# A change to a kernel

A Trainium2 kernel in raw Bass. Each change is traced through the code before it is run; then its result is given, and at the end why.

## The inputs

The reference program's inputs, by name, type and shape:

~~~text
L0_attn_x: float32 [8, 256, 128]
L0_attn_w_qkv: float32 [384, 128]
L0_attn_w_out: float32 [128, 128]
L0_ffn_router_w: float32 [128, 8]
L0_ffn_w_in: float32 [8, 128, 128]
L0_ffn_b_in: float32 [8, 128]
L0_ffn_w_out: float32 [8, 128, 128]
L0_ffn_b_out: float32 [8, 128]
~~~

## The kernel

This version passes the check below. Parts that the changes do not touch are left out, as marked.

~~~python
import concourse.bass as bass
from concourse import mybir
from contextlib import ExitStack
F32 = mybir.dt.float32
F32R = mybir.dt.float32r
BF16 = mybir.dt.bfloat16
ALU = mybir.AluOpType
ACT = mybir.ActivationFunctionType
X_AXIS = mybir.AxisListType.X
P = 128
B = 8
T = 256
E = 128
H = 16
D = E // H
NX = 8
PARTS = 3
PRODUCTS = ((0, 1), (0, 0), (0, 2), (1, 0), (1, 1), (2, 0))
ROWS = len(PRODUCTS) * D
KROWS = ROWS + PARTS
GB = 32
PAIRS = H // 2
QUADS = H // 4
TILES = B * T // P
CH = 512
CT = CH // P
NCH = B * T // CH
VW = 32
SCALE = 1.0 / float(D) ** 0.5
EPS = 1e-5
LOAD_WARM_UP = 8
MASKED = -(2.0 ** 100)
TWO_BF16_ONES = 1.0019378662109375
STACKS = 4
PICKED = 4
TURN_MAX, VALUES, S2, PV = 8, 12, 11, 15
COPY_O, TURN_O, TURN_ATTN, PROJECT_OUT, TURN_X1, LOGITS = 22, 23, 25, 26, 30, 31
PROJECT_QK = -14
LAST_S1, LAST_S2 = 8 * B - 1, 8 * B - 1 + S2
SCORE_JOBS = {0: (False, 0), 1: (True, 0), 2: (True, 2), 4: (False, 4), 5: (True, 4), 6: (True, 6)}
JOBS = 2 * len(SCORE_JOBS)
FIRST_TWICE = LAST_S1 + 2 - S2 + (LAST_S1 - S2) % 2
def batch_at(slot, offset):
    b, r = divmod(slot - offset, 8)
    return b if r == 0 and 0 <= b < B else None
def pair_at(slot):
    n = slot - S2
    return divmod(n, PAIRS) if 0 <= n < B * PAIRS else None
def quad_at(slot):
    n, r = divmod(slot - PV, 2)
    return divmod(n, QUADS) if r == 0 and 0 <= n < B * QUADS else None
def jobs_at(slot):
    b, r = divmod(slot, 8)
    if b >= B or r not in SCORE_JOBS:
        return None
    second, pair = SCORE_JOBS[r]
    return b, second, pair, b * JOBS + 2 * list(SCORE_JOBS).index(r)
def attention_moe(nc, x_t, x, wqkv_t, wout_t, router_w, w_in, b_in_t, w_out, b_out, out):
    scratch = nc.dram_tensor("scratch", [2, 2, ROWS, 2, PAIRS * T], BF16, kind="Internal").ap()
    with ExitStack() as ctx:
        def sb(name, shape, dt=F32):
            return ctx.enter_context(nc.sbuf_tensor(name, shape, dt))
        def sem(name):
            return ctx.enter_context(nc.semaphore(name))
        score_banks = ctx.enter_context(nc.psum_tensor("score_banks", [P, 3, 512], F32))
        score_bank = [score_banks[:, i, :] for i in range(3)]
        st = ctx.enter_context(nc.psum_tensor("st", [P, 2, 512], F32))
        o_bank = ctx.enter_context(nc.psum_tensor("o_bank", [P, 512], F32))
        misc = [ctx.enter_context(nc.psum_tensor(f"misc{i}", [P, 512], F32)) for i in range(2)]
        hid_bank = [score_bank[2], score_bank[0]]
        y_bank = [score_bank[1], st[:, 0, :], st[:, 1, :], o_bank[:, :]]
        gate_bank, bias_bank = misc
        ident = sb("ident", [P, P])
        ident_bf = sb("ident_bf", [P, P], BF16)
        minus_bf = sb("minus_bf", [P, P], BF16)
        edges = sb("edges", [P, 3, 64], BF16)
        idle_rows = sb("idle_rows", [P, CH], BF16)
        half_power = sb("half_power", [P, CT])
        wqkv_sb = sb("wqkv_sb", [P, 3 * E])
        wout_sb = sb("wout_sb", [P, E])
        router_sb = sb("router_sb", [P, NX])
        b_in_sb = sb("b_in_sb", [P, NX])
        b_out_rows = sb("b_out_rows", [PARTS * GB, E])
        b_out_rest = sb("b_out_rest", [PARTS * GB, E])
        b_out_part = sb("b_out_part", [PARTS * GB, E], BF16)
        b_out_stack = sb("b_out_stack", [PARTS * GB, E], BF16)
        w_in_sb = sb("w_in_sb", [P, NX, P])
# ... lines 88 to 148 left out
        v_padded = sem("v_padded")
        scores_ready, maxima = sem("scores_ready"), sem("maxima")
        max_rested, max_split = sem("max_rested"), sem("max_split")
        max_turned, max_copied = sem("max_turned"), sem("max_copied")
# ... lines 153 to 170 left out
        def pair_banks(n):
            return score_banks[:, 0:2, :] if n >= FIRST_TWICE and n % 2 == 0 else st
        block = ctx.enter_context(nc.Block())
        EARLY, LATE = slice(0, TILES // 2), slice(TILES // 2, TILES)
        def upper_half(ap):
            return ap.bitcast(BF16)[:, :, :, :, 1::2]
        picked_columns = ident_bf[:, :].rearrange("p (d r n) -> p n r d", d=D, r=2)[:, 0:PICKED, :, :]
        def pick_places(operand, part, a):
            return pick[:, operand, part, :, :].rearrange("p n (r c) -> p n r c", r=2)[:, :, :, a * D:(a + 1) * D]
        def picking_bank(n):
            return (st[:, 0, :], st[:, 1, :], o_bank[:, :])[n % 3]
        def max_stacks_in(b):
            return b // STACKS + (b % STACKS > 0)
        def stacks_in(b):
            return b // STACKS + (b % STACKS > 0)
        def projection_bank(b):
            return misc[1] if b == 1 else misc[0]
        @block.sync
        def _(sp):
            def copies(b, operand, part):
                places = [c for c, product in enumerate(PRODUCTS) if product[operand] == part]
                step = places[1] - places[0]
                at = scratch.offset + ((b % 2 * 2 + operand) * len(PRODUCTS) + places[0]) * E * T
                sp.dma_start(bass.AP(scratch.tensor, at, [[T, P], [step * E * T, len(places)], [1, T]]),
                             parts[b % 2][:, part, operand, :].unsqueeze(1).to_broadcast([P, len(places), T])).then_inc(scratch_written[b % 2], 16)
            def write_parts(b):
                if b >= 2:
                    if b == 2:
                        sp.wait_ge(first_stacked, 64)
                        sp.wait_ge(picked, PICKED)
                    else:
                        sp.wait_ge(stacked[(b - 2) % STACKS], 64 * stacks_in(b - 2))
                sp.wait_ge(part_top, b + 1)
                copies(b, 0, 0)
                copies(b, 1, 0)
                sp.wait_ge(part_mid, b + 1)
                copies(b, 0, 1)
                copies(b, 1, 1)
                sp.wait_ge(part_low, b + 1)
                q_at, k_at = PRODUCTS.index((2, 0)), len(PRODUCTS) + PRODUCTS.index((0, 2))
                at = scratch.offset + (b % 2 * 2 * len(PRODUCTS) + q_at) * E * T
                sp.dma_start(bass.AP(scratch.tensor, at, [[T, P], [(k_at - q_at) * E * T, 2], [1, T]]),
                             parts[b % 2][:, 2, :, :]).then_inc(scratch_written[b % 2], 16)
            def stack_first():
                pairs = slice(PICKED, PAIRS)
                for i, operand in enumerate((qs, ks)):
                    for r in range(2):
                        sp.dma_start(operand[0][64 * r:64 * r + ROWS, pairs, :],
                                     scratch[0, i, :, r, :].rearrange("a (n t) -> a n t", n=PAIRS)[:, pairs, :]).then_inc(first_stacked, 16)
            def load_columns(i):
                cols = slice(2 * i * T, (2 * i + 2) * T)
                sp.dma_start(x_t_sb[:, cols], x_t[:, cols]).then_inc(x_t_loaded[1 + i], 16)
            def load_rows(i):
                tiles = slice(4 * i, 4 * i + 4)
                sp.dma_start(x_sb[:, tiles, :], x.rearrange("(n p) e -> p n e", p=P)[:, tiles, :]).then_inc(x_loaded[i], 16)
            def stack(b):
                sp.wait_ge(scratch_written[b % 2], 80 * (b // 2 + 1))
                if b >= STACKS:
                    sp.wait_ge(st_ready, PAIRS * (b - STACKS + 1))
                for i, operand in enumerate((qs, ks)):
                    for r in range(2):
                        sp.dma_start(operand[b % STACKS][64 * r:64 * r + ROWS, :, :],
                                     scratch[b % 2, i, :, r, :].rearrange("a (n t) -> a n t", n=PAIRS)).then_inc(stacked[b % STACKS], 16)
            def stack_max(b):
                sp.wait_ge(max_copied, b + 1)
                for r in range(2):
                    sp.dma_start(qs[b % STACKS][64 * r + ROWS:64 * r + KROWS, :, :],
                                 max_t[b % 2][64 * r:64 * r + PARTS * PAIRS, :]).then_inc(max_stacked[b % STACKS], 16)
            sp.dma_start(wqkv_sb[:, :], wqkv_t).then_inc(qkv_w_loaded, 16)
            sp.dma_start(x_t_sb[:, 0:T], x_t[:, 0:T]).then_inc(x_t_loaded[0], 16)
            sp.dma_start(x_t_sb[:, T:2 * T], x_t[:, T:2 * T]).then_inc(x_t_loaded[1], 16)
            load_columns(1)
            sp.wait_ge(b_out_zeroed, 1)
            for i in range(PARTS):
                sp.dma_start(b_out_rows[i * GB:i * GB + PARTS * NX, :],
                             bass.AP(b_out.tensor, b_out.offset, [[0, PARTS], [E, NX], [1, E]])).then_inc(b_out_loaded, 16)
            write_parts(0)
            write_parts(1)
            sp.wait_ge(ones_ready, 1)
            sp.wait_ge(scratch_written[0], 80)
            stack_first()
            sp.wait_ge(ones_ready, 2)
            stack(1)
            sp.wait_ge(ones_late, 2)
            for slot in range(LAST_S1 + 2):
                b = batch_at(slot, TURN_MAX)
                if b:
                    stack_max(b)
                b = batch_at(slot, PROJECT_QK + 2)
                if b is not None:
                    write_parts(b)
                b = batch_at(slot, PROJECT_QK + 3)
                if b is not None:
                    stack(b)
                if slot == 9:
                    load_columns(2)
                    sp.dma_start(wout_sb[:, :], wout_t).then_inc(out_w_loaded, 16)
                    sp.dma_start(router_sb[:, :], router_w).then_inc(router_loaded, 16)
                    sp.dma_start(b_in_sb[:, :], b_in_t).then_inc(moe_w_loaded, 16)
                if slot == 25:
                    load_columns(3)
                if slot in (14, 30, 46, 54):
                    load_rows((14, 30, 46, 54).index(slot))
                if slot == 38:
                    sp.dma_start(w_in_sb[:, :, :], w_in.rearrange("e d h -> d e h")).then_inc(moe_w_loaded, 16)
                if slot == 51:
                    sp.dma_start(w_out_sb[:, :, :], w_out.rearrange("e h d -> h e d")).then_inc(moe_w_loaded, 16)
            for c in range(NCH):
                for half in range(2):
                    sp.wait_ge(y_normed, c * CT + 2 * half + 2)
                    at = c * CH + half * (CH // 2)
                    sp.dma_start(out[at:at + CH // 2, :].rearrange("(n p) e -> p n e", p=P),
                                 y_sb[:, 2 * half:2 * half + 2, :]).then_inc(stored[half], 16)
            for half in range(2):
                sp.wait_ge(stored[half], NCH * 16)
        @block.gpsimd
        def _(pool):
            pool.memset(b_out_rows[:, :], 0.0).then_inc(b_out_zeroed, 1)
            for m in (ident, ident_bf, minus_bf):
                pool.memset(m[:, :], 0.0).then_inc(base_ready, 1)
            pool.memset(edges[:, 0:2, :], 0.0).then_inc(base_ready, 1)
            pool.memset(edges[:, 2, :], MASKED).then_inc(base_ready, 1)
            pool.memset(half_power[:, :], -0.5).then_inc(half_ready, 1)
            pool.wait_ge(base_ready, 5)
            for m, one in ((minus_bf, -1.0), (ident_bf, 1.0)):
                pool.affine_select(out=m[:, :], in_=m[:, :], compare_op=ALU.not_equal, fill=one, base=0,
                                   pattern=[[-1, P]], channel_multiplier=1).then_inc(consts_ready, 1)
            for lo in (0, 64):
                pool.wait_ge(consts_ready, 2 + lo // 32)
                before, after = edges[lo:lo + 64, 0, :], edges[lo:lo + 64, 1, :]
                pool.affine_select(out=before, in_=before, compare_op=ALU.is_gt, fill=MASKED, base=0,
                                   pattern=[[1, 64]], channel_multiplier=-1).then_inc(consts_ready, 1)
                pool.affine_select(out=after, in_=after, compare_op=ALU.is_ge, fill=MASKED, base=0,
                                   pattern=[[-1, 64]], channel_multiplier=1).then_inc(consts_ready, 1)
            pool.wait_ge(consts_ready, 6)
            pool.affine_select(out=ident[:, :], in_=ident[:, :], compare_op=ALU.not_equal, fill=1.0, base=0,
                               pattern=[[-1, P]], channel_multiplier=1).then_inc(consts_ready, 1)
            for par in range(2):
                pool.memset(v_sb[par][:, :, :, :], 0.0).then_inc(v_zeroed, 1)
            pool.wait_ge(v_zeroed, 2)
            for par in range(2):
                for kt in range(2):
                    for s in range(2):
                        ones = v_sb[par][:, kt, :, :].rearrange("p (t s j) c -> p t s j c", t=2, s=2)[:, :, s, :, (D + 1) * s + D]
                        pool.memset(ones, 1.0).then_inc(v_ones, 1)
            for e in range(NX):
                pool.memset(rank_w[:, :, e:e + 1], float(NX - e)).then_inc(rank_ready, 1)
            pool.memset(gate_parts[:, :, :, :], 0.0).then_inc(gate_pad, 1)
            def stack_b_out():
                pool.wait_ge(b_out_loaded, 16 * PARTS)
                pool.tensor_copy(b_out_part[:, :], b_out_rows[:, :]).then_inc(b_out_steps, 1)
                pool.wait_ge(b_out_steps, 1)
                pool.tensor_tensor(b_out_rest[:, :], b_out_rows[:, :], b_out_part[:, :], ALU.subtract).then_inc(b_out_steps, 1)
                pool.tensor_copy(b_out_stack[0:GB, :], b_out_rows[0:GB, :]).then_inc(b_out_steps, 1)
                pool.wait_ge(b_out_steps, 3)
                pool.tensor_copy(b_out_part[:, :], b_out_rest[:, :]).then_inc(b_out_steps, 1)
                pool.wait_ge(b_out_steps, 4)
                pool.tensor_copy(b_out_stack[GB:2 * GB, :], b_out_rest[GB:2 * GB, :]).then_inc(b_out_steps, 1)
                pool.wait_ge(b_out_steps, 5)
                pool.tensor_tensor(b_out_stack[2 * GB:3 * GB, :], b_out_rest[2 * GB:3 * GB, :], b_out_part[2 * GB:3 * GB, :],
                                   ALU.subtract).then_inc(b_out_steps, 1)
                pool.wait_ge(b_out_steps, 6)
            def split_gates(c):
                def block(a):
                    return gate_parts[:, :, :, a * NX:(a + 1) * NX]
                def thrice(ap):
                    return ap.unsqueeze(2).to_broadcast([P, CT, PARTS, NX])
                own = gate[:, c * CT:(c + 1) * CT, :]
                pool.wait_ge(gate_done, 1 + c // 2)
                if c:
                    pool.wait_ge(gate_turned, c)
                pool.tensor_copy(block(0), thrice(own)).then_inc(gate_split, 1)
                pool.wait_ge(gate_split, c * 4 + 1)
                pool.tensor_tensor(gate_rest[:, :, :], own, gate_parts[:, :, 0, 0:NX], ALU.subtract).then_inc(gate_split, 1)
                pool.wait_ge(gate_split, c * 4 + 2)
                pool.tensor_copy(block(1), thrice(gate_rest[:, :, :])).then_inc(gate_split, 1)
                pool.wait_ge(gate_split, c * 4 + 3)
                pool.tensor_tensor(block(2), thrice(gate_rest[:, :, :]), block(1), ALU.subtract).then_inc(gate_split, 1)
            def first_deviation(b):
                pool.wait_ge(moments_done, 2 * b + 2)
                if b:
                    pool.wait_ge(x1_done, 2 * b)
                pool.tensor_scalar(var_eps[:, :], moments[:, :, 1], EPS, None, ALU.add).then_inc(eps_added, 1)
                pool.wait_ge(eps_added, b + 1)
                pool.tensor_tensor(rstd[:, :], var_eps[:, :], half_power[:, 0:2], ALU.pow).then_inc(rstd_done, 1)
            def mask_probs(b, g):
                pool.wait_ge(exp_done, PAIRS * b + 2 * g + 2)
                own, other = probs[g][:, 0:3:2, :, :], probs[g][:, 1, :, :]
                pool.affine_select(out=own, in_=own, compare_op=ALU.is_ge, fill=0.0, base=0,
                                   pattern=[[0, 2], [0, 4], [1, P]], channel_multiplier=-1).then_inc(masked, 1)
                pool.affine_select(out=other, in_=other, compare_op=ALU.is_gt, fill=0.0, base=0,
                                   pattern=[[0, 4], [-1, P]], channel_multiplier=1).then_inc(masked, 1)
            stack_b_out()
            for i in range(2, STACKS):
                pool.memset(ks[i], 1.0).then_inc(ones_late, 1)
            pool.wait_ge(half_ready, 1)
            for slot in range(LAST_S2 + 2):
                b = batch_at(slot, PROJECT_OUT + 1)
                if b is not None:
                    first_deviation(b)
                n = quad_at(slot + PV - S2 - 2)
                if n is not None:
                    mask_probs(*n)
            pool.wait_ge(gate_pad, 1)
            split_gates(0)
            first_deviation(B - 1)
            def second_deviation(c):
                for half in range(2):
                    two = slice(2 * half, 2 * half + 2)
                    pool.wait_ge(moments2_done, c * CT + 2 * half + 2)
                    pool.tensor_scalar(var2[:, two], moments2[:, two, 1], EPS, None, ALU.add).then_inc(eps2_added, 1)
                    pool.wait_ge(eps2_added, c * 2 + half + 1)
                    pool.tensor_tensor(rstd2[:, two], var2[:, two], half_power[:, two], ALU.pow).then_inc(rstd2_done, 1)
            for c in range(NCH):
                if c + 1 < NCH:
                    split_gates(c + 1)
                second_deviation(c)
        @block.scalar
        def _(act):
            def exponentials(b, p):
                g = p // 2
                if p % 2 == 0 and b:
                    act.wait_ge(pv_done, QUADS * (b - 1) + g + 1)
                act.wait_ge(st_ready, PAIRS * b + p + 1)
                two = slice(2 * (p % 2), 2 * (p % 2) + 2)
                nc.scalar.activation(probs[g][:, :, two, :].rearrange("p k j c -> p j k c"),
                                     pair_banks(PAIRS * b + p)[:, :, 0:3 * P].rearrange("p j (k c) -> p j k c", k=3), ACT.Exp, scale=SCALE).then_inc(exp_done, 1)
            def take_top(b):
                act.wait_ge(qk_projected, b + 1)
                if b >= 2:
                    act.wait_ge(scratch_written[b % 2], 80 * (b // 2))
                nc.scalar.activation(parts[b % 2][:, 0, :, :], projection_bank(b)[:, :].rearrange("p (a t) -> p a t", a=2), ACT.Copy).then_inc(part_top, 1)
            def take_middle(b):
                act.wait_ge(part_rest, b + 1)
                nc.scalar.activation(parts[b % 2][:, 1, :, :], projection_bank(b)[:, :].rearrange("p (a t) -> p a t", a=2), ACT.Copy).then_inc(part_mid, 1)
            def copy_max(b):
                act.wait_ge(max_turned, b + 1)
                if b == 2:
                    act.wait_ge(st_ready, PAIRS)
                elif b > 2:
                    act.wait_ge(max_stacked[(b - 2) % STACKS], 32 * max_stacks_in(b - 2))
                nc.scalar.activation(max_t[b % 2][:, :], misc[0][:, :].bitcast(BF16)[:, 0:T], ACT.Copy).then_inc(max_copied, 1)
            def pad_v(b):
                act.wait_ge(v_projected, b + 1)
                if b >= 2:
                    act.wait_ge(pv_done, QUADS * (b - 1))
                else:
                    act.wait_ge(v_ones, 8)
                for kt in range(2):
                    for s in range(2):
                        dst = v_sb[b % 2][:, kt, :, (D + 1) * s:(D + 1) * s + D].rearrange("p (t s j) c -> p t s j c", t=2, s=2)[:, :, s, :, :]
                        src = misc[1][:, kt * E:(kt + 1) * E].rearrange("p (t s j c) -> p t s j c", t=2, s=2, j=4)[:, :, s, :, :]
                        nc.scalar.activation(dst, src, ACT.Copy).then_inc(v_padded, 1)
            def copy_output(b):
                act.wait_ge(pv_done, QUADS * (b + 1))
                if b:
                    act.wait_ge(o_turned, b)
                nc.scalar.activation(o_t[:, :, :], o_bank[:, :].rearrange("p (t q) -> p t q", t=2), ACT.Copy).then_inc(o_copied, 1)
            def copy_attention(b):
                act.wait_ge(attn_turned, b + 1)
                if b:
                    act.wait_ge(projected, b)
                nc.scalar.activation(attn_t[:, :], misc[0][:, 0:T], ACT.Copy).then_inc(attn_copied, 1)
            def copy_x1(b):
                act.wait_ge(x1_turned, b + 1)
                if b:
                    act.wait_ge(x1_lo_done, b)
                    act.wait_ge(logits_ready, b)
                nc.scalar.activation(x1_t[:, :], misc[0][:, 0:T], ACT.Copy).then_inc(x1_copied, 1)
            def copy_logits(b):
                act.wait_ge(logits_ready, b + 1)
                nc.scalar.activation(logits[:, 2 * b:2 * b + 2, :],
                                     misc[0][:, 0:2 * NX].rearrange("p (n e) -> p n e", n=2), ACT.Copy).then_inc(logits_copied, 1)
            def route_exponentials(tiles, k):
                act.wait_ge(route_shifted, k)
                nc.scalar.activation(route[1][:, tiles, :], route[0][:, tiles, :], ACT.Exp).then_inc(route_exp, 1)
            def fill_picks():
                act.wait_ge(pick_zeroed, 1)
                act.wait_ge(consts_ready, 2)
                for a, (part, _) in enumerate(PRODUCTS):
                    nc.scalar.activation(pick_places(0, part, a), picked_columns, ACT.Copy).then_inc(picks_ready, 1)
            def take_even(n):
                act.wait_ge(picked, n + 1)
                nc.scalar.activation(stacks[0][0:ROWS, :, n, :], picking_bank(n)[0:ROWS, :].rearrange("p (o t) -> p o t", o=2), ACT.Copy).then_inc(even_stacked, 1)
# ... lines 455 to 459 left out
            for n in range(PICKED):
                take_even(n)
            for slot in range(LAST_S2 + 1):
                n = pair_at(slot)
                if n is not None:
                    exponentials(*n)
                for offset, piece in ((TURN_MAX, copy_max), (TURN_ATTN, copy_attention), (PROJECT_QK, take_top), (PROJECT_QK + 1, take_middle),
                                      (VALUES, pad_v), (COPY_O, copy_output), (TURN_X1, copy_x1), (LOGITS, copy_logits)):
                    b = batch_at(slot, offset)
                    if b is not None:
                        piece(b)
                if slot == LAST_S1 + 3:
                    route_exponentials(EARLY, 1)
            def gelu(c, e):
                n = c * NX + e
                act.wait_ge(hid_ready, n + 1)
                if n >= 2:
                    act.wait_ge(y_ready, n - 1)
                nc.scalar.activation(hid[e % 2][:, :], hid_bank[e % 2], ACT.Gelu_apprx_tanh,
                                     bias=b_in_sb[:, e:e + 1]).then_inc(gelu_done, 1)
            def copy_gates(c):
                act.wait_ge(gate_turned, c + 1)
                if c:
                    act.wait_ge(bias_ready, c)
                nc.scalar.activation(gate_t[:, :], gate_bank[0:PARTS * GB, :].bitcast(BF16)[:, 0:CH], ACT.Copy).then_inc(gate_copied, 1)
            def second_norm(c, n):
                if n == 0:
                    act.wait_ge(shift2_ready, c + 1)
                if n % 2 == 0 and c:
                    act.wait_ge(stored[n // 2], c * 16)
                nc.scalar.activation(y_sb[:, n, :], x1[:, c * CT + n, :], ACT.Identity, bias=shift2[:, n:n + 1], scale=rstd2[:, n:n + 1]).then_inc(y_normed, 1)
# ... lines 491 to 523 left out
        def _(dve):
            links = 0
            def link(ins, meanwhile=None):
                nonlocal links
                links += 1
                ins.then_inc(routing, 1)
                if meanwhile:
                    meanwhile()
                dve.wait_ge(routing, links)
            def route_shift(tiles, last):
                wide = row_stat[0][:, tiles].unsqueeze(2).to_broadcast([P, TILES // 2, NX])
                dve.wait_ge(logits_copied, last + 1)
                link(nc.vector.tensor_reduce(row_stat[0][:, tiles], logits[:, tiles, :], X_AXIS, ALU.max))
                nc.vector.tensor_tensor(route[0][:, tiles, :], logits[:, tiles, :], wide, ALU.subtract).then_inc(route_shifted, 1)
            def choose(tiles, k, stage, meanwhile=None):
                def wide(ap):
                    return ap[:, tiles].unsqueeze(2).to_broadcast([P, TILES // 2, NX])
                def first_largest(p, one_hot):
                    r4 = route[4][:, tiles, :]
                    link(nc.vector.tensor_reduce(row_stat[3][:, tiles], p, X_AXIS, ALU.max), meanwhile)
                    link(nc.vector.tensor_tensor(r4, p, wide(row_stat[3]), ALU.is_equal), meanwhile)
                    link(nc.vector.tensor_tensor(r4, r4, rank_w[:, tiles, :], ALU.mult), meanwhile)
                    link(nc.vector.tensor_reduce(row_stat[4][:, tiles], r4, X_AXIS, ALU.max), meanwhile)
                    link(nc.vector.tensor_tensor(one_hot, r4, wide(row_stat[4]), ALU.is_equal), meanwhile)
# ... lines 548 to 563 left out
            def take_low(b):
                p = parts[b % 2]
                dve.wait_ge(part_mid, b + 1)
                nc.vector.tensor_tensor(p[:, 2, :, :], projection_bank(b)[:, :].rearrange("p (a t) -> p a t", a=2), p[:, 1, :, :],
                                        ALU.subtract).then_inc(part_low, 1)
            def take_maxima(b, second, pair, job):
                top = max_parts[b % 2][:, :, :, 0, :]
                if job % JOBS == 0 and b >= 2:
                    dve.wait_ge(max_turned, b - 1)
                for r in range(2):
                    dve.wait_ge(scores_ready, job + r + 1)
                    bank = score_bank[(job + r) % 3]
                    if second:
                        nc.vector.tensor_reduce(top[:, 1, r, pair:pair + 2], bank[:, 0:384].rearrange("p (h c) -> p h c", h=2),
                                                X_AXIS, ALU.max, negate=True).then_inc(maxima, 1)
                    else:
                        nc.vector.tensor_reduce(top[:, 0, r, pair:pair + 4], bank[:, :].rearrange("p (h c) -> p h c", h=4),
                                                X_AXIS, ALU.max, negate=True).then_inc(maxima, 1)
            def split_max(b):
                part = max_parts[b % 2]
                upper = upper_half(part[:, :, :, :, :])
                dve.wait_ge(maxima, JOBS * (b + 1))
                nc.vector.tensor_tensor(part[:, :, :, 1, :], part[:, :, :, 0, :], upper[:, :, :, 0, :], ALU.subtract).then_inc(max_rested, 1)
                dve.wait_ge(max_rested, b + 1)
                nc.vector.tensor_tensor(part[:, :, :, 2, :], part[:, :, :, 1, :], upper[:, :, :, 1, :], ALU.subtract).then_inc(max_split, 1)
# ... lines 589 to 603 left out
            def first_residual(b):
                dve.wait_ge(projected, b + 1)
                dve.wait_ge(x_loaded[b // 2], 16)
                if b:
                    dve.wait_ge(x1_done, 2 * b)
                nc.vector.tensor_tensor(resid[:, :, :], misc[1][:, 0:T].rearrange("p (n e) -> p n e", n=2),
                                        x_sb[:, 2 * b:2 * b + 2, :], ALU.add).then_inc(resid_done, 1)
            def first_stats(b):
                dve.wait_ge(resid_done, b + 1)
                for n in range(2):
                    nc.vector.bn_stats(stats[:, n, :], resid[:, n, :]).then_inc(stats_done, 1)
            def first_moments(b):
                dve.wait_ge(stats_done, 2 * b + 2)
                for n in range(2):
                    nc.vector.bn_aggr(moments[:, n, :], stats[:, n, :]).then_inc(moments_done, 1)
            def first_norm(b):
                dve.wait_ge(rstd_done, b + 1)
                for n in range(2):
                    nc.vector.tensor_scalar(x1[:, 2 * b + n, :], resid[:, n, :], moments[:, n, 0:1], rstd[:, n:n + 1],
                                            ALU.subtract, ALU.mult).then_inc(x1_done, 1)
            def split_x1(b):
                cols = slice(b * T, (b + 1) * T)
                dve.wait_ge(x1_copied, b + 1)
                nc.vector.tensor_copy(x1_hi[:, cols], x1_t[:, :]).then_inc(x1_hi_done, 1)
                dve.wait_ge(x1_hi_done, b + 1)
                nc.vector.tensor_tensor(x1_lo[:, cols], x1_t[:, :], x1_hi[:, cols].bitcast(F32), ALU.subtract).then_inc(x1_lo_done, 1)
            def split_weights():
                dve.wait_ge(moe_w_loaded, 16 * 3)
                nc.vector.tensor_copy(w_in_hi[:, :, :], w_in_sb[:, :, :]).then_inc(w_hi_done, 1)
                dve.wait_ge(w_hi_done, 1)
                nc.vector.tensor_tensor(w_in_lo[:, :, :], w_in_sb[:, :, :], w_in_hi[:, :, :].bitcast(F32), ALU.subtract).then_inc(w_lo_done, 1)
            def ones_below(i):
                nc.vector.memset(ks[i].rearrange("p n t -> p (n t)").bitcast(F32), TWO_BF16_ONES).then_inc(ones_ready, 1)
# ... lines 637 to 647 left out
            def take_odd(n):
                dve.wait_ge(picked, n + 1)
                nc.vector.tensor_copy(stacks[0][64:64 + ROWS, :, n, :], picking_bank(n)[64:64 + ROWS, :].rearrange("p (o t) -> p o t", o=2)).then_inc(odd_stacked, 1)
            nc.vector.memset(idle_rows[:, :], 0.0).then_inc(idle_zeroed, 1)
            nc.vector.memset(pick[:, :, :, :, :].rearrange("p o a n c -> p (o a n c)").bitcast(F32), 0.0).then_inc(pick_zeroed, 1)
            ones_below(0)
# ... lines 654 to 660 left out
            for n in range(PICKED):
                take_odd(n)
            for slot in range(LAST_S2 + 1):
                b = batch_at(slot, TURN_O + 1)
                if b is not None:
                    normalise(b)
                b = batch_at(slot, PROJECT_OUT + 1)
                if b is not None:
                    first_stats(b)
                    first_moments(b)
                b = batch_at(slot, TURN_X1 - 1)
                if b is not None:
                    first_norm(b)
                n = jobs_at(slot)
                if n is not None:
                    take_maxima(*n)
                b = batch_at(slot, TURN_MAX - 1)
                if b is not None:
                    split_max(b)
                b = batch_at(slot, PROJECT_OUT)
                if b is not None:
                    first_residual(b)
                b = batch_at(slot, PROJECT_QK + 1)
                if b is not None:
                    take_low(b)
                b = batch_at(slot, TURN_X1 + 1)
                if b is not None:
                    split_x1(b)
                if slot == LAST_S1 + 2:
                    split_weights()
                if slot == LAST_S1 + 1:
                    route_shift(EARLY, B // 2 - 1)
                if slot > LAST_S1 + 3 and slot <= LAST_S1 + 7:
                    choose(EARLY, 1, slot - LAST_S1 - 4)
            def token_rows(c, n):
                return x1[:, c * CT + n, :]
            def add_share(c, e, n):
                nc.vector.scalar_tensor_tensor(token_rows(c, n), y_bank[e % 4][:, n * E:(n + 1) * E], gate[:, c * CT + n, e:e + 1],
                                               token_rows(c, n), ALU.mult, ALU.add).then_inc(y_added, 1)
            def add_tile(c, e, n):
                if n == 0:
                    dve.wait_ge(y_ready, c * NX + e + 1)
                if e == NX - 2:
                    if n == 0:
                        dve.wait_ge(bias_added, c + 1)
                elif e:
                    dve.wait_ge(y_added, c * (NX * CT) + (e - 1) * CT + n + 1)
                add_share(c, e, n)
            def add_expert(c, e):
                for n in range(CT):
                    add_tile(c, e, n)
# ... lines 712 to 722 left out
            def add_bias(c):
                dve.wait_ge(bias_ready, c + 1)
                dve.wait_ge(y_added, c * (NX * CT) + (NX - 2) * CT)
                rows = x1[:, c * CT:(c + 1) * CT, :]
                nc.vector.tensor_tensor(rows, bias_bank[:, :].rearrange("p (n e) -> p n e", n=CT), rows, ALU.add).then_inc(bias_added, 1)
            def second_stats(c, half):
                dve.wait_ge(y_added, c * (NX * CT) + (NX - 1) * CT + 2 * half + 2)
                for n in (2 * half, 2 * half + 1):
                    nc.vector.bn_stats(stats2[:, n, :], token_rows(c, n)).then_inc(stats2_done, 1)
            def second_moments(c, half):
                dve.wait_ge(stats2_done, c * CT + 2 * half + 2)
                for n in (2 * half, 2 * half + 1):
                    nc.vector.bn_aggr(moments2[:, n, :], stats2[:, n, :]).then_inc(moments2_done, 1)
            def second_norm(c, half):
                dve.wait_ge(rstd2_done, c * 2 + half + 1)
                dve.wait_ge(stored[half], c * 16)
                for n in (2 * half, 2 * half + 1):
                    nc.vector.tensor_scalar(y_sb[:, n, :], token_rows(c, n), moments2[:, n, 0:1], rstd2[:, n:n + 1],
                                            ALU.subtract, ALU.mult).then_inc(y_normed, 1)
            def second_shift(c):
                dve.wait_ge(rstd2_done, c * 2 + 2)
                nc.vector.scalar_tensor_tensor(shift2[:, :], moments2[:, :, 0], -1.0, rstd2[:, :], ALU.mult, ALU.mult).then_inc(shift2_ready, 1)
            first_stats(B - 2)
            first_moments(B - 2)
            first_norm(B - 2)
            add_expert(0, 0)
            split_x1(B - 2)
            add_expert(0, 1)
            normalise(B - 1)
            add_expert(0, 2)
            add_expert(0, 3)
            first_residual(B - 1)
            first_stats(B - 1)
            first_moments(B - 1)
            add_expert(0, 4)
            first_norm(B - 1)
            add_expert(0, 5)
            add_bias(0)
            add_expert(0, 6)
            add_last_expert(0)
            add_expert(1, 0)
            second_shift(0)
            split_x1(B - 1)
            add_expert(1, 1)
            route_shift(LATE, B - 1)
            add_expert(1, 2)
            add_expert(1, 3)
            shares = iter([(e, n) for e in range(4, NX - 2) for n in range(CT)])
            for stage in range(4):
                choose(LATE, 2, stage, lambda: stage < 2 and add_tile(1, *next(shares)))
            for e, n in shares:
                add_tile(1, e, n)
            add_bias(1)
            add_expert(1, NX - 2)
            dve.wait_ge(y_normed, CT)
            add_last_expert(1)
            for c in range(2, NCH):
                add_expert(c, 0)
                second_shift(c - 1)
                for e in range(1, NX - 2):
                    add_expert(c, e)
                add_bias(c)
                add_expert(c, NX - 2)
                dve.wait_ge(y_normed, c * CT)
                add_last_expert(c)
            second_norm(NCH - 1, 0)
            second_norm(NCH - 1, 1)
        @block.tensor
        def _(pe):
            mm = nc.tensor.matmul
            def keep_warm(count):
                for _ in range(count):
                    mm(o_bank[:, :], idle_rows[:, 0:P], idle_rows[:, :], start=True, stop=True)
            def project_qk(b):
                bank = projection_bank(b)
                for a in range(2):
                    last = mm(bank[:, a * T:(a + 1) * T], wqkv_sb[:, a * E:(a + 1) * E], x_t_sb[:, b * T:(b + 1) * T],
                              start=a == 0, stop=a == 1, skip_group_check=True)
                last.then_inc(qk_projected, 1)
            def subtract_top(b):
                pe.wait_ge(part_top, b + 1)
                mm(projection_bank(b)[:, :], minus_bf[:, :], parts[b % 2][:, 0, :, :], start=False, stop=True, skip_group_check=True).then_inc(part_rest, 1)
            def project_v(b):
                if b == 1:
                    pe.wait_ge(v_padded, 4)
                elif b:
                    pe.wait_ge(resid_done, b - 1)
                for kt in range(2):
                    at = b * T + kt * P
                    last = mm(misc[1][:, kt * E:(kt + 1) * E], x_t_sb[:, at:at + P], wqkv_sb[:, 2 * E:3 * E], start=True, stop=True)
                last.then_inc(v_projected, 1)
            def scores(b, second, pair, job):
                q, k = qs[b % STACKS], ks[b % STACKS]
                heads, width = (2, 192) if second else (4, P)
                if job == 0:
                    pe.wait_ge(even_stacked, PICKED)
                    pe.wait_ge(odd_stacked, PICKED)
                if job == JOBS // 2:
                    pe.wait_ge(first_stacked, 64)
                if b and job % JOBS == 0:
                    pe.wait_ge(stacked[b % STACKS], 64 * stacks_in(b))
                for r in range(2):
                    if job + r >= 3:
                        pe.wait_ge(maxima, job + r - 2)
                    bank = score_bank[(job + r) % 3][:, 0:heads * width].rearrange("p (h c) -> p h c", h=heads)
                    rows = slice(64 * r, 64 * r + 64)
                    for half in range(2):
                        cols = slice(64 * half, 64 * half + 64)
                        if second:
                            at = bank[cols, :, :].rearrange("p h (a c) -> p h a c", a=3)[:, :, 0:3:2, :]
                            mask = edges[rows, 0:2, :].unsqueeze(1).to_broadcast([64, heads, 2, 64])
                        elif half:
                            at = bank[cols, :, 64:P]
                            mask = edges[rows, 1, :].unsqueeze(1).to_broadcast([64, heads, 64])
                        else:
                            at = bank[cols, :, :]
                            mask = edges[rows, 1:3, :].rearrange("p a c -> p (a c)").unsqueeze(1).to_broadcast([64, heads, P])
                        mm(at, ident_bf[rows, 64 * r:64 * r + 64], mask, start=True, stop=True)
                for i in range(heads):
                    for r in range(2):
                        rows = slice(64 * r, 64 * r + ROWS)
                        bank = score_bank[(job + r) % 3]
                        for half in range(2):
                            lo = 64 * half
                            if second:
                                keys, queries = slice(lo, lo + 192), slice(P + lo, P + lo + 64)
                            else:
                                keys, queries = slice(0, 64 + lo), slice(lo, lo + 64)
                            last = mm(bank[lo:lo + 64, i * width:i * width + keys.stop - keys.start], q[rows, pair + i, queries], k[rows, pair + i, keys],
                                      start=False, stop=True, skip_group_check=True)
                        if i == heads - 1:
                            last.then_inc(scores_ready, 1)
            def turned_scores(b, p):
                q, k = qs[b % STACKS], ks[b % STACKS]
                if b == 0 and p == 0:
                    pe.wait_ge(max_copied, 1)
                    pe.wait_ge(max_picks, 3)
# ... lines 860 to 862 left out
                if n == FIRST_TWICE:
                    pe.wait_ge(maxima, B * JOBS)
                elif n > FIRST_TWICE:
                    pe.wait_ge(exp_done, n - 1)
# ... lines 867 to 869 left out
                for kt in range(2):
                    for half in range(2):
                        for r in range(2):
                            rows, cols = slice(64 * r, 64 * r + (KROWS if b else ROWS)), slice(64 * half, 64 * half + 64)
                            at = kt * P + 64 * half
                            last = mm(to[cols, r, kt * T:kt * P + T], k[rows, p, at:at + 64], q[rows, p, kt * P:T], start=b > 0 or kt == 0, stop=b > 0, skip_group_check=True)
                for kt in range(2):
                    for half in range(2):
                        for r in range(2):
                            if b == 0:
                                rows, cols = slice(64 * r, 64 * r + 64), slice(64 * half, 64 * half + 64)
                                last = mm(to[cols, r, kt * T:kt * P + T], pick_max[rows, p, :], max_t[0][rows, kt * P:T], start=False, stop=True, skip_group_check=True)
                last.then_inc(st_ready, 1)
            def weigh_values(b, g):
                t, s = g // 2, g % 2
                pe.wait_ge(masked, 2 * (QUADS * b + g) + 2)
                if g == 0:
                    pe.wait_ge(v_padded, 4 * b + 4)
                    if b:
                        pe.wait_ge(o_copied, b)
                for kt in range(2):
                    for j in range(4):
                        v = v_sb[b % 2][:, kt, 4 * g + j, :]
                        rows = slice(VW * j, VW * (j + 1))
                        if kt == 0:
                            last = mm(o_bank[rows, t * T:(t + 1) * T], v, probs[g][:, 0:2, j, :], start=s == 0, stop=s == 1, skip_group_check=True)
                        else:
                            last = mm(o_bank[rows, t * T + P:(t + 1) * T], v, probs[g][:, 2, j, :], start=False, stop=s == 1, skip_group_check=True)
                last.then_inc(pv_done, 1)
            def pick_pair(n):
                if n >= 3:
                    pe.wait_ge(even_stacked, n - 2)
                    pe.wait_ge(odd_stacked, n - 2)
                for operand in range(2):
                    for part in range(PARTS):
                        last = mm(picking_bank(n)[:, operand * T:(operand + 1) * T], pick[:, operand, part, n, :], parts[0][:, part, operand, :],
                                  start=operand + part == 0, stop=part == PARTS - 1, skip_group_check=True)
                last.then_inc(picked, 1)
            def turn_max(b):
# ... lines 909 to 928 left out
            def turn_attention(b):
                if b + 2 < B:
                    pe.wait_ge(max_copied, b + 3)
                else:
                    pe.wait_ge(logits_copied, b)
                pe.wait_ge(normed, 4 * b + 4)
                for n in range(2):
                    last = nc.tensor.transpose(misc[0][:, n * P:(n + 1) * P], attn[:, n, :], ident[:, :])
                last.then_inc(attn_turned, 1)
            def project_out(b):
                pe.wait_ge(attn_copied, b + 1)
                for n in range(2):
                    last = mm(misc[1][:, n * E:(n + 1) * E], attn_t[:, n * P:(n + 1) * P], wout_sb[:, :], start=True, stop=True)
                last.then_inc(projected, 1)
            def turn_x1(b):
                if b + 5 < B:
                    pe.wait_ge(part_low, b + 6)
                pe.wait_ge(x1_done, 2 * b + 2)
                for n in range(2):
                    last = nc.tensor.transpose(misc[0][:, n * P:(n + 1) * P], x1[:, 2 * b + n, :], ident[:, :])
                last.then_inc(x1_turned, 1)
            def route_logits(b):
                pe.wait_ge(x1_copied, b + 1)
                for n in range(2):
                    last = mm(misc[0][:, n * NX:(n + 1) * NX], x1_t[:, n * P:(n + 1) * P], router_sb[:, :], start=True, stop=True)
                last.then_inc(logits_ready, 1)
            def first_layer(c, e):
                n = c * NX + e
                if n == 1:
                    pe.wait_ge(exp_done, B * PAIRS - 1)
                if n >= 2:
                    pe.wait_ge(gelu_done, n - 1)
                cols = slice(c * CH, (c + 1) * CH)
                for i, (w, xx) in enumerate(((w_in_lo, x1_hi), (w_in_hi, x1_lo), (w_in_hi, x1_hi))):
                    last = mm(hid_bank[e % 2], w[:, e, :], xx[:, cols], start=i == 0, stop=i == 2)
                last.then_inc(hid_ready, 1)
            def second_layer(c, e):
# ... lines 966 to 973 left out
                for i in range(CT):
                    last = mm(y_bank[e % 4][:, i * E:(i + 1) * E], hid[e % 2][:, i * P:(i + 1) * P], w_out_sb[:, e, :], start=True, stop=True)
                last.then_inc(y_ready, 1)
            def turn_gates(c):
                pe.wait_ge(gate_split, c * 4 + 4)
                turned = gate_bank[0:PARTS * GB, :].bitcast(BF16)
                for n in range(CT):
                    last = nc.tensor.transpose(turned[:, n * P:(n + 1) * P], gate_parts[:, n, :, :].rearrange("p a g -> p (a g)"), ident_bf[:, :])
                last.then_inc(gate_turned, 1)
            def biases(c):
                pe.wait_ge(gate_copied, c + 1)
                if c:
                    pe.wait_ge(bias_added, c)
                else:
                    pe.wait_ge(b_out_steps, 6)
                for n in range(CT):
                    last = mm(bias_bank[:, n * E:(n + 1) * E], gate_t[:, n * P:(n + 1) * P], b_out_stack[:, :], start=True, stop=True)
                last.then_inc(bias_ready, 1)
            def unit(c, e):
                first_layer(c, e)
                second_layer(c, e - 1)
            pe.wait_ge(idle_zeroed, 1)
            keep_warm(LOAD_WARM_UP)
            pe.wait_ge(qkv_w_loaded, 16)
            pe.wait_ge(consts_ready, 1)
# ... lines 999 to 1007 left out
            for slot in range(LAST_S2 + 1):
                n = pair_at(slot)
                if n is not None:
                    turned_scores(*n)
                elif 0 < slot < S2:
                    keep_warm(2)
                n = jobs_at(slot)
                if n is not None:
                    scores(*n)
                b = batch_at(slot, TURN_MAX)
                if b is not None:
                    turn_max(b)
                b = batch_at(slot, TURN_ATTN)
                if b is not None:
                    if b == 0:
                        pe.wait_ge(out_w_loaded, 16)
                    turn_attention(b)
                b = batch_at(slot, PROJECT_OUT)
                if b is not None:
                    project_out(b)
                b = batch_at(slot, PROJECT_QK)
                if b is not None:
                    if b % 2 == 0:
                        pe.wait_ge(x_t_loaded[1 + b // 2], 16)
                    if b == 2:
                        pe.wait_ge(part_low, 2)
                    elif b < 5:
                        pe.wait_ge(max_copied, b - 2)
                    else:
                        pe.wait_ge(attn_copied, b - 4)
                    project_qk(b)
                b = batch_at(slot, VALUES)
                if b is not None:
                    project_v(b)
                b = batch_at(slot, TURN_X1)
                if b is not None:
                    turn_x1(b)
                b = batch_at(slot, TURN_O)
                if b is not None:
                    turn_output(b)
                b = batch_at(slot, LOGITS)
                if b is not None:
                    if b == 0:
                        pe.wait_ge(router_loaded, 16)
                    route_logits(b)
                n = quad_at(slot)
                if n is not None:
                    weigh_values(*n)
                b = batch_at(slot, PROJECT_QK + 1)
                if b is not None:
                    subtract_top(b)
                if slot == LAST_S2 - 1:
                    pe.wait_ge(w_lo_done, 1)
                    pe.wait_ge(maxima, B * JOBS)
                    first_layer(0, 0)
            weigh_values(B - 1, QUADS - 2)
            first_layer(0, 1)
            second_layer(0, 0)
            weigh_values(B - 1, QUADS - 1)
            unit(0, 2)
            turn_x1(B - 2)
            unit(0, 3)
            route_logits(B - 2)
            turn_output(B - 1)
            unit(0, 4)
            turn_attention(B - 1)
            unit(0, 5)
            project_out(B - 1)
            unit(0, 6)
            turn_gates(0)
            first_layer(0, 7)
            pe.wait_ge(resid_done, B)
            biases(0)
            second_layer(0, 6)
            first_layer(1, 0)
            second_layer(0, 7)
            pe.wait_ge(gate_copied, 1)
            turn_x1(B - 1)
            unit(1, 1)
            route_logits(B - 1)
            for e in range(2, NX):
                unit(1, e)
                if e == 4:
                    pe.wait_ge(logits_copied, B)
                    turn_gates(1)
                if e == 6:
                    biases(1)
            for c in range(2, NCH):
                first_layer(c, 0)
                second_layer(c - 1, NX - 1)
                for e in range(1, NX):
                    unit(c, e)
                    if e == 4:
                        turn_gates(c)
                    if e == 6:
                        biases(c)
            second_layer(NCH - 1, NX - 1)
_OUT = (B, T, E)
def kernel(L0_attn_x, L0_attn_w_qkv, L0_attn_w_out, L0_ffn_router_w, L0_ffn_w_in, L0_ffn_b_in, L0_ffn_w_out, L0_ffn_b_out):
    import numpy as np
    import concourse.bacc as bacc
    from concourse.bass_utils import run_bass_kernel_spmd
    x = np.asarray(L0_attn_x)
# ... lines 1111 to 1129 left out
    args = [nc.dram_tensor(name, a.shape, F32, kind="ExternalInput").ap() for name, a in arrays.items()]
    args.append(nc.dram_tensor("out", (B * T, E), F32, kind="ExternalOutput").ap())
# ... lines 1132 to 1135 left out
~~~

## The check

Each version is built for the chip and then run in the instruction-level simulator with its race detector on. The run must end, and the outputs must be finite and agree with the reference within bounds. A version can fail by a data race, a semaphore race, a deadlock, NaN or inf, wrong values, a read of memory that it has not written, or a refusal by the build. The simulator fills memory that was never written with NaN and refuses most reads of bytes that still belong to an earlier tile.

## Change 1, to the kernel above

~~~diff
--- before.py
+++ after.py
@@ -35,7 +35,7 @@
 PICKED = 4
 TURN_MAX, VALUES, S2, PV = 8, 12, 11, 15
 COPY_O, TURN_O, TURN_ATTN, PROJECT_OUT, TURN_X1, LOGITS = 22, 23, 25, 26, 30, 31
-PROJECT_QK = -14
+PROJECT_QK, STACK = -14, -8
 LAST_S1, LAST_S2 = 8 * B - 1, 8 * B - 1 + S2
 SCORE_JOBS = {0: (False, 0), 1: (True, 0), 2: (True, 2), 4: (False, 4), 5: (True, 4), 6: (True, 6)}
 JOBS = 2 * len(SCORE_JOBS)
@@ -259,19 +259,19 @@
                 b = batch_at(slot, PROJECT_QK + 2)
                 if b is not None:
                     write_parts(b)
-                b = batch_at(slot, PROJECT_QK + 3)
-                if b is not None:
+                b = batch_at(slot, STACK)
+                if b is not None and b > 1:
                     stack(b)
-                if slot == 9:
+                if slot == 10:
                     load_columns(2)
                     sp.dma_start(wout_sb[:, :], wout_t).then_inc(out_w_loaded, 16)
                     sp.dma_start(router_sb[:, :], router_w).then_inc(router_loaded, 16)
                     sp.dma_start(b_in_sb[:, :], b_in_t).then_inc(moe_w_loaded, 16)
                 if slot == 25:
                     load_columns(3)
-                if slot in (14, 30, 46, 54):
-                    load_rows((14, 30, 46, 54).index(slot))
-                if slot == 38:
+                if slot in (17, 33, 49, 57):
+                    load_rows((17, 33, 49, 57).index(slot))
+                if slot == 41:
                     sp.dma_start(w_in_sb[:, :, :], w_in.rearrange("e d h -> d e h")).then_inc(moe_w_loaded, 16)
                 if slot == 51:
                     sp.dma_start(w_out_sb[:, :, :], w_out.rearrange("e h d -> h e d")).then_inc(moe_w_loaded, 16)
@@ -365,12 +365,12 @@
                 pool.memset(ks[i], 1.0).then_inc(ones_late, 1)
             pool.wait_ge(half_ready, 1)
             for slot in range(LAST_S2 + 2):
-                b = batch_at(slot, PROJECT_OUT + 1)
-                if b is not None:
-                    first_deviation(b)
                 n = quad_at(slot + PV - S2 - 2)
                 if n is not None:
                     mask_probs(*n)
+                b = batch_at(slot, PROJECT_OUT + 1)
+                if b is not None:
+                    first_deviation(b)
             pool.wait_ge(gate_pad, 1)
             split_gates(0)
             first_deviation(B - 1)
@@ -790,9 +790,9 @@
         @block.tensor
         def _(pe):
             mm = nc.tensor.matmul
-            def keep_warm(count):
+            def keep_warm(count, bank=o_bank[:, :]):
                 for _ in range(count):
-                    mm(o_bank[:, :], idle_rows[:, 0:P], idle_rows[:, :], start=True, stop=True)
+                    mm(bank, idle_rows[:, 0:P], idle_rows[:, :], start=True, stop=True)
             def project_qk(b):
                 bank = projection_bank(b)
                 for a in range(2):
@@ -1056,9 +1056,10 @@
                 b = batch_at(slot, PROJECT_QK + 1)
                 if b is not None:
                     subtract_top(b)
+                if slot > LAST_S1 + 1 and slot < LAST_S2 - 1:
+                    keep_warm(2, hid_bank[0])
                 if slot == LAST_S2 - 1:
                     pe.wait_ge(w_lo_done, 1)
-                    pe.wait_ge(maxima, B * JOBS)
                     first_layer(0, 0)
             weigh_values(B - 1, QUADS - 2)
             first_layer(0, 1)
~~~

### Trace

1. The diff, hunk by hunk.
 - Constants: adds `STACK = -8`.
 - SP loop: `stack(b)` moves from offset `PROJECT_QK + 3` = -11 to -8, guarded by `b > 1`. It touches `scratch`, `qs`, `ks`, `stacked`, and reads `scratch_written`, `st_ready`.
 - SP loads: slot 9 becomes 10; `load_rows` moves from 14, 30, 46, 54 to 17, 33, 49, 57; the `w_in` load moves from 38 to 41. These touch `x_t_sb`, `x_sb`, `wout_sb`, `router_sb`, `b_in_sb`, `w_in_sb` and their load semaphores.
 - Pool loop: `mask_probs` now precedes `first_deviation` within a slot (`probs`, `masked`; `var_eps`, `rstd`, `eps_added`, `rstd_done`).
 - PE: `keep_warm` gains a `bank` argument; two calls per slot go to `hid_bank[0]`; `pe.wait_ge(maxima, B * JOBS)` before `first_layer(0, 0)` is removed.

2. Slots of `stack`. `batch_at(slot, -8)` gives a batch where slot + 8 = 8b, so slot = 8(b-1). Slot 0 gives b = 1, already done by `stack(1)` before the loop; does it run twice? `b > 1` stops that. Slot 8 gives b = 2, slot 16 gives 3, slot 48 gives 7; slot 56 gives 8, rejected by `b < B`. None on other slots is caught by `b is not None` first. All of batches 2 to 7 are stacked once, inside `range(65)`.

3. Scratch order on SP. `write_parts(b)` is at slot 8b-12: b = 2 at 4, 3 at 12, 7 at 44. `stack(b)` at 8b-8 follows it, and waits `scratch_written[b % 2]` at `80 * (b // 2 + 1)`: 160 for b = 2, where batches 0 and 2 give 80 each (two copies of four plus one DMA, 5 times 16). Could `write_parts(b + 2)` raise that count, or overwrite the scratch half, too early? It runs at 8b+4 and waits `stacked[b % STACKS]` at `64 * stacks_in(b)`: for b = 2, 64, from the four DMAs issued at slot 8, four slots before `write_parts(3)` and twelve before `write_parts(4)` at 20. The wait is on a full count, which is what the Trainium skill's DMA page asks for when a later DMA depends on an earlier one.

4. Ring reuse of `qs` and `ks`. For b = 4 (slot 24), `st_ready` at 8 says all turned scores of batch 0 are done. The last, n = 7, is at PE slot 18. Scores of batch 0 precede it on PE, and the Trainium skill's tensor page says matmuls complete in program order. For b = 7 the wait is 32, reached at n = 31, PE slot 42. `stack_max(b)` at 8b+8 writes rows 48 to 50 of each half, disjoint from rows 0 to 47, and still follows SP's `st_ready` wait at 8b-8. Batches 2 and 3 are covered against the `ks` memset by `sp.wait_ge(ones_late, 2)` before the loop.

5. New possibility of a cycle: at slot 16 SP now does `stack_max(1)` before `stack(3)`; formerly `stack(3)` went out at 13. In general `stack(b)` sits behind `stack_max(b - 2)`, which waits `max_copied` at b-1.
 - ACT's `copy_max(b - 2)` is at slot 8b-8 and waits PE's `turn_max(b - 2)` at slot 8b-8.
 - PE in that slot runs `scores(b - 1)` before `turn_max(b - 2)`, waiting `stacked` of batch b-1, issued at slot 8b-16.
 - For b of 5 and more, `copy_max(b - 2)` waits `max_stacked` of batch b-4, issued at 8b-24; for b = 4 it waits `st_ready` at 8, reached at PE slot 18.
 - The consumer, `scores(b)`, is at PE slot 8b, after all of these. For b = 3: `stack_max(1)` needs PE slot 16, `scores(3)` is at 24. For b = 7: slot 48 against 56.
 - `write_parts(b + 1)` at 8b-4 needs `project_qk(b + 1)` at PE slot 8b-6, which needs at most `attn_copied` of b-3, ACT slot 8b-7.
 Every printed edge points to an earlier slot. The waits inside `turn_max` are left out and unchanged.

6. Moved loads. `load_columns(2)` at slot 10 raises `x_t_loaded[3]`; PE waits it at `project_qk(4)`, slot 18. SP up to slot 10 needs only `write_parts(2)` and `stack(2)`, whose PE work is at slots 2 and 3. `out_w_loaded` is awaited at PE slot 25 and `router_loaded` at 31. `x_loaded[i]` is awaited by `first_residual(2i)` at DVE slots 26, 42, 58, 74 against issue at 17, 33, 49, 57. SP's slot 56 needs `max_copied` 7 from ACT slot 56, short of 74. `moe_w_loaded` still collects three increments of 16 (slots 10, 41, 51), and `split_weights` waits 48 at slot 65. The reads keep their own waits, so lateness costs time only.

7. Pool reorder. `mask_probs` runs on odd slots from 13, n = (slot - 13) / 2; `first_deviation(b)` at 8b+27. They meet at every such slot.
 - First meeting, slot 27: n = 7, (1, 3), waiting `exp_done` 16, given by ACT at slot 26. Does that need `rstd_done` of batch 0? Its consumer `first_norm(0)` is at DVE slot 29 and `turn_x1(0)` at PE slot 30, both later.
 - Middle, b = 3, slot 51: n = 19, `exp_done` 40, pair 39 at ACT slot 50; `first_norm(3)` is at 53.
 - Last, slot 75: n = 31 waits `exp_done` 64, pair 63 at ACT slot 74, then `first_deviation(6)`. PE after its loop does `weigh_values(7, 3)` before `turn_x1(6)`, the same order.
 Buffers of the two functions are disjoint, and `weigh_values` waits `masked` itself. `var_eps` reuse stays behind `x1_done` 2b, which implies the earlier `pow` ended. No cycle and no lost order.

8. `keep_warm(2, hid_bank[0])`: with `LAST_S1` = 63 and `LAST_S2` = 74, it runs at slots 65 to 72. `hid_bank[0]` is `score_bank[2]`, [128, 512] fp32, one bank; the operands are the same `idle_rows` as before, already behind `idle_zeroed`. Default `o_bank[:, :]` keeps the other calls.
 Does DVE still read bank 2 at slot 65? The last score job is 95, and 95 % 3 = 2, so bank 2 is the very last bank `take_maxima` reads, at slot 62. An order is required.
 In slot 65 PE first calls `turned_scores` for n = 65 - 11 = 54. `FIRST_TWICE` = 63 + 2 - 11 + 52 % 2 = 54, so `if n == FIRST_TWICE: pe.wait_ge(maxima, B * JOBS)` runs, waiting 96, the full total. The warm call comes later in the same PE slot. Part of `turned_scores` is left out, but this branch is printed, and its `exp_done, n - 1` pairing agrees with n being the flat pair number.

9. Other users of bank 2 during 65 to 72: `pair_banks` returns `score_banks[:, 0:2, :]` or `st`, so ACT's exponentials read banks 0, 1 and `st` only. `o_bank`, live with attention sums then, is not the target. The next writer is `first_layer(0, 0)` at 73, `start=i == 0`, on the same engine, clearing and overwriting the zeros.

10. Removed wait at slot 73: the value 96 was already awaited on PE at slot 65, and `maxima` only rises to 96. `first_layer(0, 1)` on `score_bank[0]` keeps `exp_done` at 63, which covers pair 62. Is `first_layer(0, 0)` exposed to DVE's reads? The slot-65 wait precedes it in PE program order, so no.

11. Weighing. No printed line gives a fault. The riskiest new access is the idle matmul into `score_bank[2]` at slot 65, and `pe.wait_ge(maxima, B * JOBS)` at n = 54 closes it. The second risk, SP blocking on `stack_max` ahead of `stack`, resolves to earlier slots throughout. The forecast is that the version passes.

Verdict before the run: it passes the check (chance of passing: 93 in 100).

### Result

The version passed the check.

## Why change 1 passed

A near version failed with a data race:

~~~text
RaceCondition: Single-core race (core 0)
WRITE(stack1) without proper synchronization with prior op WRITE(stack1) that updates stacked1 to 16, but this WRITE only waited on stacked1 >= 0. Both are SDMA packets (numbered per (queue, engine) ring, over the whole run, in the order their producers registered them): prior is packets on HWDGE queue of SP (qSPDynamicHW) engines 0,1,2,3,4,5,6,7,8,9,10,11,12,13,14,15 (#21 on engine 0); current is packets on HWDGE queue of SP (qSPDynamicHW) engines 0,1,2,3,4,5,6,7,8,9,10,11,12,13,14,15 (#25 on engine 0): same ring (engine 0), but no packet from #21 up to (not including) #25 carries DMB or WB,  [cut]
[cut]
~~~

From that version to this one:

~~~diff
--- before.py
+++ after.py
@@ -261,5 +261,5 @@
                     write_parts(b)
                 b = batch_at(slot, STACK)
-                if b is not None:
+                if b is not None and b > 1:
                     stack(b)
                 if slot == 10:
~~~

The easiest place to break was `stack(1)`. With `STACK = -8`, `batch_at(0, STACK)` returns 1, but SP has already issued `stack(1)` before the loop. The guard `if b is not None and b > 1:` skips slot 0, so the loop stacks only batches 2 to 7, at slots 8 to 48.

The near version lacked `b > 1`. At slot 0 it issued the same four DMAs again. The only wait in that call was `scratch_written[1]` at 80, since `b >= STACKS` is false; nothing waited on `stacked[1]`. The message fits: a write of `stack1` against a prior write that updates `stacked1` to 16, while having waited only for `stacked1 >= 0`, both on SP's queue, packets #21 and #25 on engine 0. That spacing likely matches four DMAs per call.

The message names what is missing: a sufficient wait on `stacked1`, or a packet between the two that carries DMB or WB. The Trainium skill's DMA page gives the rule: two DMAs on one queue are not ordered, and the order that a kernel author has is the full completion count. Not run: the repeat would also leave `stacked[1]` at 128, the very count `scores(5)` awaits.

The other new write, `keep_warm(2, hid_bank[0])` from slot 65, is safe because `pe.wait_ge(maxima, B * JOBS)` runs at `FIRST_TWICE`, 54, earlier in slot 65. That makes the wait removed before `first_layer(0, 0)` redundant.

On a chip. No chip run of this version is shown, and a pass in the simulator leaves that open.

The trace in hindsight. The forecast was right. Step 2 decided it: it found that slot 0 yields batch 1, already stacked, and closed that with `b > 1`, exactly the line the near version lacks. Step 8 soundly closed the warm matmuls with the wait for 96 at n = 54, though the line defining `n` inside `turned_scores` is left out.

Step 5's "Every printed edge points to an earlier slot" is false. `stack_max(b - 2)`, `copy_max(b - 2)` and `turn_max(b - 2)` all fall in slot 8b-8. Step 11 repeats it: "resolves to earlier slots throughout". Order within that slot is PE, then ACT, then SP, with no printed edge back, so the printed lines give no cycle; the waits inside `turn_max` are left out. Step 3's "two copies of four plus one DMA" is also miscounted: `write_parts` calls `copies` four times, one DMA each, and adds one DMA, so its 5 times 16 stands. The pass settles the doubts over deadlock and Pool order in the simulator only.

To carry over. When a loop's slot offset for a DMA step is moved, recompute which batches the loop now yields and compare them with the calls made before the loop. A repeated DMA write on the same queue must be ordered behind the first one's completion, for example by a wait on its full completion count.
